# A change to a kernel

A Trainium2 kernel in raw Bass. Each change is traced through the code before it is run; then its result is given, and at the end why.

## The inputs

The reference program's inputs, by name, type and shape:

~~~text
x: float32 [2, 256, 64, 64]
L0_conv_qkv_w: float32 [768, 256]
L0_conv_height_rel: float32 [127, 64]
L0_conv_width_rel: float32 [127, 64]
L0_ffn_gate_w: float32 [256, 8]
L0_ffn_gate_b: float32 [8]
L0_ffn_w1: float32 [8, 256, 1024]
L0_ffn_b1: float32 [8, 1024]
L0_ffn_w2: float32 [8, 1024, 256]
L0_ffn_b2: float32 [8, 256]
~~~

## The kernel

This version passes the check below. Parts that the changes do not touch are left out, as marked.

~~~python
import concourse.bass as bass
from concourse import mybir
from contextlib import ExitStack
F32 = mybir.dt.float32
F16 = mybir.dt.float16
I32 = mybir.dt.int32
U32 = mybir.dt.uint32
ALU = mybir.AluOpType
ACT = mybir.ActivationFunctionType
AX = mybir.AxisListType
P = 128
BATCH, C, SIDE = 2, 256, 64
TOK = SIDE * SIDE
HEADS, DH = 4, 64
KC = C // P
NT = TOK // P
QB = 512
NB = TOK // QB
SUB = QB // P
ROWS = QB // SIDE
UNITS = TOK // (2 * P)
NBUF = 4
VW = 2 * DH + 1
WIN = 2 * SIDE - 1
WINP = SIDE - 1 + P
EXPERTS, FF, CAP = 8, 1024, 1280
TT = BATCH * NT
ST = CAP // P
SLOTS = EXPERTS * CAP
KF = FF // P
CHUNKS = [(0, 4), (4, 3), (7, 3)]
# ... lines 32 to 37 stand in the diff
def halves_in(u, more, more2):
# ... lines 39 to 51 stand in the diff
    def sem(name):
        return ctx.enter_context(nc.semaphore(name))
    XN = sb("XN", [P, KC, TOK], F32)
    T = sb("T", [P, NT, C], F32)
    V = sb("V", [P, HEADS, NT, VW + 1], F16)
    VS = sb("VS", [P, NT, VW + 1], F16)
    QA = sb("QA", [P, TOK], F16)
    QBf = sb("QBf", [P, TOK], F16)
    QC = [sb(f"QC{i}", [P, TOK], F16) for i in range(2)]
    KA = sb("KA", [P, TOK], F16)
    KB = sb("KB", [P, TOK], F16)
    KCC = sb("KCC", [P, TOK], F16)
# ... lines 64 to 69 stand in the diff
    RELL = sb("RELL", [DH, 2, WINP], F16)
    G = sb("G", [P, SUB, SIDE], F32)
    G2 = sb("G2", [P, SUB, SIDE], F32)
    MROW = sb("MROW", [P, SUB], F32)
    MNEG = sb("MNEG", [P, SUB], F32)
    DIAG = sb("DIAG", [P, SUB, P], F16)
# ... lines 76 to 82 stand in the diff
    PVR = sb("PVR", [P, SUB], F32)
    PVO = G2
    EPS6 = sb("EPS6", [P, 1], F32)
    EPS5 = sb("EPS5", [P, 1], F32)
    MV = sb("MV", [P, NT, 2], F32)
    RSTD = sb("RSTD", [P, NT], F32)
    RSTD2 = sb("RSTD2", [P, NT], F32)
    PLF = PL[:].rearrange("p a b n -> p (a b n)").bitcast(F32)
    XNT = QBf[:].bitcast(F32).rearrange("p (a c) -> p a c", a=2 * NG4)
    REL = PLF[0:DH, 0:2 * WINP].rearrange("p (a w) -> p a w", a=2)
# ... lines 93 to 103 stand in the diff
    IE = sb("IE", [P, EXPERTS], F32)
    IDS = sb("IDS", [P, TT], I32)
    LG = sb("LG", [P, NT, EXPERTS], F32)
# ... lines 107 to 119 left out
    s_passed = sem("s_passed")
# ... lines 121 to 127 left out
    s_slots = sem("s_slots")
    s_sc = sem("s_sc")
    s_scd = sem("s_scd")
# ... lines 131 to 146 stand in the diff
    s_qk = sem("s_qk")
    s_qkh = sem("s_qkh")
    s_qkl = sem("s_qkl")
    s_dup = sem("s_dup")
    s_rw = sem("s_rw")
    s_rwh = sem("s_rwh")
    s_rwl = sem("s_rwl")
    s_mx = sem("s_mx")
    s_mxr = sem("s_mxr")
# ... lines 156 to 159 left out
    s_diag = sem("s_diag")
    s_win = sem("s_win")
    s_r = sem("s_r")
    s_rhh = sem("s_rhh")
    s_rhl = sem("s_rhl")
# ... lines 165 to 170 stand in the diff
    s_pvo = sem("s_pvo")
    s_out = sem("s_out")
    s_st = sem("s_st")
    s_mv = sem("s_mv")
    s_ts = sem("s_ts")
    s_tr = sem("s_tr")
    s_tn = sem("s_tn")
    s_tx = sem("s_tx")
    s_te = sem("s_te")
    s_lg = sem("s_lg")
    s_lge = sem("s_lge")
    s_td = sem("s_td")
    s_xd = [sem(f"s_xd{i}") for i in range(2)]
    NCONST = 11
    with nc.Block() as block:
        @block.sync
        def _(sp):
            sp.dma_start(REL[:, 0, 0:WIN], hrt).then_inc(s_const, 16)
            sp.dma_start(REL[:, 1, 0:WIN], wrt).then_inc(s_const, 16)
            sp.dma_start(WV[:], wv.rearrange("(k p) n -> p k n", p=P)).then_inc(s_const, 16)
            sp.dma_start(KA[DH:P, :], onehots[0]).then_inc(s_const, 16)
            sp.dma_start(KB[DH:P, :], onehots[0]).then_inc(s_const, 16)
            sp.dma_start(KCC[DH:P, :], onehots[1]).then_inc(s_const, 16)
            sp.dma_start(IDF[:], ident_h).then_inc(s_const, 16)
            sp.dma_start(GW[:], gate_w.rearrange("(k p) e -> p k e", p=P)).then_inc(s_const, 16)
            sp.dma_start(UT[:], utri).then_inc(s_const, 16)
            sp.dma_start(GB[:], gate_b.partition_broadcast(P)).then_inc(s_const, 16)
            sp.dma_start(IE[:], iota_e).then_inc(s_const, 16)
            sp.wait_ge(s_ones, 1)
# ... lines 200 to 209 stand in the diff
                with sp.Fori(0, HEADS) as h:
                    sp.wait_ge(s_qkl, START + (b * HEADS + h) * NB)
                    sp.dma_start(WH[:], whead[bass.ds(h, 1)].rearrange("o (k p) n -> p (o k) n", p=P)).then_inc(s_wh, 16)
# ... lines 213 to 219 stand in the diff
            sp.wait_ge(s_td, START + BATCH * 16)
            sp.wait_ge(s_zero, 32)
            for i in range(2):
# ... lines 223 to 229 stand in the diff
            nc.gpsimd.memset(EPS5[:], 1e-5)
            nc.gpsimd.memset(V[:, :, :, DH:DH + 1], S16)
            nc.gpsimd.memset(ONE[:], 1.0)
            nc.gpsimd.memset(ONES_T[:], 1.0)
            nc.gpsimd.memset(CNT[:], 0.0)
            nc.gpsimd.memset(ZERO, 0).then_inc(s_ones, 1)
# ... lines 236 to 243 stand in the diff
                    win = bass.ds(j * (-ROWS) + (SIDE - ROWS), 2 * SIDE)
                    nc.gpsimd.tensor_copy(WB[:, 0, 0:2 * SIDE], RELH[:, 0, win])
# ... lines 246 to 251 stand in the diff
                                                 IDW[:, t, :], None, bounds_check=SLOTS - 1, oob_is_err=False)\
                      .then_inc(s_sc, 16)
                pool.wait_ge(s_sc, (b + 1) * (NT * 16))
                pool.sem_inc(s_scd, 1)
            pool.wait_ge(s_sc, TT * 16)
        @block.tensor
        def _(pe):
            mm = nc.tensor.matmul
            def cols(j, size=QB):
                return bass.ds(j * size, size)
            def scores(n, j, jq, u, buf_unit, halves=((), ())):
                bank = 2 * (buf_unit % 2)
                pe.wait_ge(s_e, n * UNITS + buf_unit + NBUF - 1)
                for i in range(2):
                    t = 2 * u + i
                    for d, k in halves[i]:
                        max_half(n + d, j + d, k)
                    out = SP[:, bank + i, :]
                    mm(out, KA[:, t * P:(t + 1) * P], QA[:, cols(jq)], start=True, stop=False)
                    mm(out, KB[:, t * P:(t + 1) * P], QBf[:, cols(jq)], start=False, stop=False)
# ... lines 272 to 278 stand in the diff
                    out = PV[:, ns // 2, (ns % 2) * VW:(ns % 2 + 1) * VW]
                    for i in range(2):
# ... lines 281 to 287 left out
            def max_half(n, j, k):
                pe.wait_ge(s_mxr, n * HALVES + k + 1)
                if k == 0:
                    pe.wait_ge(s_rhl, START + n)
                mm(MX[:, k % 2, :], QA[:, bass.ds(j * QB + (k // 8) * P, P)], KA[:, (k % 8) * QB:(k % 8 + 1) * QB],
                   start=True, stop=True).then_inc(s_mx, 1)
            def height_by_token(n):
                pe.wait_ge(s_mxr, (n + 1) * HALVES + 2)
# ... lines 296 to 301 left out
            def height_minus_max(n):
                pe.wait_ge(s_diag, START + n + 1)
                for ns in range(SUB):
                    mm(MX[:, 1, ns * P:(ns + 1) * P], ONEH[:], DIAG[:, ns, :], start=(ns == 0), stop=False,
                       skip_group_check=True)
                for r in range(ROWS):
                    hi, lo = (WB[:, i, ROWS - 1 - r:ROWS - 1 - r + SIDE] for i in range(2))
                    qh, ql = (QS[:, i, r * SIDE:(r + 1) * SIDE] for i in range(2))
                    out = MX[0:DH, 1, r * SIDE:(r + 1) * SIDE]
                    mm(out, hi, qh, start=False, stop=False, skip_group_check=True)
                    mm(out, lo, qh, start=False, stop=False, skip_group_check=True)
                    last = mm(out, hi, ql, start=False, stop=True, skip_group_check=True)
# ... lines 314 to 361 stand in the diff
                        for w in range(ROWS):
                            col = g * ROWS + w
                            hi, lo = (t[:, 1, SIDE - 1 - col:2 * SIDE - 1 - col] for t in (RELH, RELL))
# ... lines 365 to 367 left out
                            mm(out, lo, qh, start=False, stop=False, skip_group_check=True)
                            last = mm(out, hi, ql, start=False, stop=True, skip_group_check=True)
# ... lines 370 to 383 stand in the diff
                            inner = ([], []) if u == U_CHAIN + 1 else (now[0:1], now[1:2])
                            if u == U_CHAIN and more:
# ... lines 386 to 388 left out
                            elif more:
                                if u == UNITS - 2:
                                    pe.wait_ge(s_rhl, START + n + 2)
# ... lines 392 to 397 left out
                    with pe.Fori(0, NB - 2) as j:
                        block_of(n0 + j, j, True, True)
# ... lines 400 to 416 stand in the diff
                logits(NT - 1)
                pe.wait_ge(s_oh, b + 1)
                oh = OH[:].rearrange("p t e -> p (t e)")
                mm(SP[:, 0, 0:NT * EXPERTS], UT[:], oh, start=True, stop=True)
                mm(SP[:, 1, 0:NT * EXPERTS], ONE[:], oh, start=True, stop=True).then_inc(s_cnt, 1)
        @block.scalar
        def _(act):
            A = nc.scalar.activation
            def exp_unit(n, buf_unit):
# ... lines 426 to 435 stand in the diff
                    last = A(QC[i][DH:DH + 32, bass.ds(j * QB, QB)], MX[32 * i:32 * i + 32, 1, :], ACT.Copy)
                last.then_inc(s_rhh, 1)
            def diagonal(n):
                act.wait_ge(s_rel, 3)
                act.wait_ge(s_r, START + n)
                wait_apart(act, s_mneg, n + 1, s_passed)
                for ns in range(SUB):
                    last = A(DIAG[:, ns, :], IDH[:], ACT.Copy, scale=MNEG[:, ns:ns + 1])
                last.then_inc(s_diag, 1)
            act.wait_ge(s_const, NCONST * 16)
            act.wait_ge(s_ones, 1)
            A(RELH[:], REL[:], ACT.Copy).then_inc(s_rel, 1)
# ... lines 448 to 484 stand in the diff
                        wait_apart(act, s_xd[i], START + b * (NT // NG4 // 2 * 16), s_passed)
                    A(QBf[0:DH, :], QA[0:DH, :], ACT.Copy)
                    A(KCC[0:DH, :], KA[0:DH, :], ACT.Copy)
                    wait_apart(act, s_qkl, START + (hh + 1) * NB, s_passed)
                    A(QC[1][0:DH, :], QC[0][0:DH, :], ACT.Copy).then_inc(s_dup, 1)
# ... lines 490 to 493 left out
                    def block_of(n, j, more):
# ... lines 495 to 501 left out
                        act.wait_ge(s_pv, (n + 1) * UNITS + NBUF)
                        act.wait_ge(s_out, START + n)
                        for i in range(2):
                            last = A(PVS[:, 2 * i:2 * i + 2, :], PV[:, i, 0:2 * VW].rearrange("p (s v) -> p s v", s=2), ACT.Copy)
                        last.then_inc(s_pvs, 1)
# ... lines 507 to 516 stand in the diff
                A(EX[:], LG[:], ACT.Exp).then_inc(s_ex, 1)
# ... lines 518 to 525 stand in the diff
                nc.vector.tensor_reduce(G[:, k // 8, (k % 8) * 8:(k % 8 + 1) * 8],
                                        MX[:, k % 2, :].rearrange("p (h w) -> p h w", w=SIDE), AX.X, ALU.max).then_inc(s_mxr, 1)
            def row_maximum(n):
                dve.wait_ge(s_rh, n + 1)
                rh = MX[:, 0, 0:SUB * (SIDE + 1)].rearrange("p (s w) -> p s w", s=SUB)
                dve.wait_ge(s_mxr, (n + 1) * HALVES + 2)
                nc.vector.scalar_tensor_tensor(G2[0:64], rh[0:64, :, 1:SIDE + 1], S16, G[0:64], ALU.mult, ALU.add)
                nc.vector.scalar_tensor_tensor(G2[64:P], rh[64:P, :, 0:SIDE], S16, G[64:P], ALU.mult, ALU.add).then_inc(s_g2, 1)
                dve.wait_ge(s_g2, n + 1)
                nc.vector.tensor_reduce(MROW[:], G2[:], AX.X, ALU.max).then_inc(s_mrow, 1)
                dve.wait_ge(s_mrow, n + 1)
                dve.wait_ge(s_diag, START + n)
                nc.vector.tensor_scalar(MNEG[:], MROW[:], -1.0 / S16, S16 * SHIFT, ALU.mult, ALU.add).then_inc(s_mneg, 1)
            def height_low(n, j):
                col = bass.ds(j * QB, QB)
                dve.wait_ge(s_rhh, n + 1)
                for i in range(2):
                    last = nc.vector.tensor_tensor(QC[i][DH + 32:P, col], MX[32 * i:32 * i + 32, 1, :], QC[i][DH:DH + 32, col],
                                                   ALU.subtract)
                last.then_inc(s_rhl, 1)
# ... lines 546 to 604 stand in the diff
                        nc.vector.tensor_tensor(PVO[:], PVS[:, :, 0:DH], PVS[:, :, DH + 1:VW], ALU.add).then_inc(s_pvo, 1)
                        dve.wait_ge(s_pvr, n + 1)
# ... lines 607 to 610 left out
                        last.then_inc(s_out, 1)
# ... lines 612 to 628 left out
                    with dve.Fori(1, NB - 2) as j:
                        block_of(n0 + j, j, True, True, True)
                    block_of(n0 + NB - 2, NB - 2, True, False, True)
# ... lines 632 to 654 stand in the diff
                NSTEPS = 18
                def link(ins):
                    ins.then_inc(s_v, 1)
                    steps[0] += 1
                    wait_apart(dve, s_v, b * NSTEPS + steps[0], s_passed)
                def wide(a):
                    return a.unsqueeze(2).broadcast_to([P, NT, EXPERTS])
# ... lines 662 to 664 left out
                wait_apart(dve, s_lge, START + b + 1, s_passed)
# ... lines 666 to 671 left out
                V_.tensor_tensor(OH[:], CA[:], wide(R_("code")), ALU.is_equal).then_inc(s_oh, 1)
                wait_apart(dve, s_ex, b + 1, s_passed)
                link(V_.tensor_reduce(R_("sum"), EX[:], AX.X, ALU.add))
                V_.reciprocal(R_("prob"), R_("sum"))
                wait_apart(dve, s_cnt, b + 1, s_passed)
# ... lines 677 to 690 left out
                wait_apart(dve, s_scd, START + b, s_passed)
                dve.wait_ge(s_ids, 1)
                V_.tensor_copy(SCAT[:], R_("slot"))
                V_.tensor_copy(IDW[:, :, 0], IDS[:, bass.ds(b * NT, NT)])
                V_.tensor_copy(IDW[:, :, 1].bitcast(F32), R_("w"))
# ... lines 696 to 702 stand in the diff
    y_dram = nc.dram_tensor("y_dram", [SLOTS + 1, C], F32, kind="Internal").ap()
# ... lines 704 to 710 stand in the diff
        with ExitStack() as ctx:
            combine(nc, ctx, GATH, y_dram, t_dram, out)
def experts(nc, ctx, ident, w1, b1, w2, b2, xn_dram, slot_tab, y_dram):
    XS, WS, HS = 16.0, 256.0, 16.0
    NXG = 5
    NPC = 8
    PIECE = KC * FF // NPC
    FMAX = 3.4028234663852886e38
    def sbx(name, shape, dt):
        return ctx.enter_context(nc.sbuf_tensor(name, shape, dt))
    def sem(name):
        return ctx.enter_context(nc.semaphore(name))
# ... lines 723 to 731 left out
    TRP, HP, YP = PS[:, 0:2, :], PS[:, 2:5, :], PS[:, 5:8, :]
# ... lines 733 to 753 left out
    s_passed = sem("e_passed")
# ... lines 755 to 772 left out
    with nc.Block() as block:
# ... lines 774 to 828 left out
        def _(pe):
            mm = nc.tensor.matmul
# ... lines 831 to 892 left out
        def piece(buf, par, part, q):
            src, dst = (W1F, W1P[par]) if q < NPC else (W2F, W2P[par])
# ... lines 895 to 897 left out
        def _(act):
            A = nc.scalar.activation
            def split_high(m, par, q):
                act.wait_ge(s_w, (m + 1) * 32)
                act.wait_ge(s_y, m * ST)
                src, dst = piece(None, par, 0, q)
# ... lines 904 to 912 left out
            def turned(mt, par, lo, hi):
                for s in range(lo, hi):
                    act.wait_ge(s_xt, mt * ST + s + 1 + NXG)
                    A(XTH[:, par, :, s * P:(s + 1) * P], TRP[:, s % 2, 0:C].rearrange("p (k n) -> p k n", k=KC), ACT.Copy,
                      scale=XS).then_inc(s_xh, 1)
            def hidden_of(m, par, more):
                for c in range(NCH):
# ... lines 920 to 923 left out
                    for f in range(KF):
                        g = c * KF + f
                        wait_apart(act, s_h, m * HU + g + 1, s_passed)
                        src = HP[:, g % 3, 0:nt * P]
                        bias = B1[:, bass.ds(m, 1), f]
# ... lines 929 to 940 left out
        def _(dve):
            V_ = nc.vector
            def split_low(m, par, q):
                dve.wait_ge(s_wh, m * (2 * NPC) + q + 1)
                src, lo = piece(None, par, 1, q)
                _, hi = piece(None, par, 0, q)
# ... lines 947 to 1004 left out
def combine(nc, ctx, GATH, y_dram, t_dram, out):
# ... lines 1006 to 1008 left out
    def sb(name, shape, dt):
        return ctx.enter_context(nc.sbuf_tensor(name, shape, dt))
    def sem(name):
        return ctx.enter_context(nc.semaphore(name))
# ... lines 1013 to 1018 left out
    s_passed = sem("c_passed")
    s_ic = sem("c_index")
    s_f = sem("c_final")
    with nc.Block() as block:
# ... lines 1023 to 1039 left out
        def _(pool):
            with pool.Fori(0, NG // NBF) as i:
                for b in range(NBF):
                    wait_apart(pool, s_f, START + i * NBF + max(b + 1 - NBF, 0), s_passed)
                    nc.gpsimd.tensor_copy(GATHC[:, b, :], GATH[:, bass.ds((i * NBF + b) * GRP, GRP)]).then_inc(s_ic, 1)
                    wait_apart(pool, s_ic, i * NBF + b + 1, s_passed)
# ... lines 1046 to 1056 left out
def kernel(**inputs):
# ... lines 1058 to 1063 left out
    heads = qkv.reshape(3, HEADS, DH, C)
    col = np.arange(TOK) % SIDE
# ... lines 1066 to 1072 stand in the diff
        "hrt": np.asarray(inputs["L0_conv_height_rel"]).T,
        "wrt": np.asarray(inputs["L0_conv_width_rel"]).T,
        "onehots": (S16 * np.stack([side == col, side % (SIDE // 2) == row % (SIDE // 2)])).astype(np.float16),
        "ident": np.eye(P, dtype=np.float32),
        "utri": np.triu(np.ones((P, P), np.float32), 1),
        "iota_e": np.tile(np.arange(EXPERTS, 0, -1, dtype=np.float32), (P, 1)),
# ... lines 1079 to 1095 left out
~~~

## The check

Each version is built for the chip and then run in the instruction-level simulator with its race detector on. The run must end, and the outputs must be finite and agree with the reference within bounds. A version can fail by a data race, a semaphore race, a deadlock, NaN or inf, wrong values, a read of memory that it has not written, or a refusal by the build. The simulator fills memory that was never written with NaN and refuses most reads of bytes that still belong to an earlier tile.

## Change 1, to the kernel above

~~~diff
--- before.py
+++ after.py
@@ -32,6 +32,8 @@
 S16 = 16.0
 QK = S16 * DH ** -0.5
 SHIFT = 7.0
+POOL_UNITS = UNITS // 4
+VEC_UNITS = UNITS - POOL_UNITS
 HALVES = 2 * UNITS
 AHEAD = 8
 U_CHAIN = 12
@@ -39,13 +41,20 @@
     if u < U_CHAIN:
         return [(1, AHEAD + 2 * u + i) for i in range(2)] if more else []
     return [(2, k) for k in {12: (), 13: (0, 1), 14: (2, 3, 4), 15: (5, 6, 7)}[u]] if more2 else []
+def by_pool(u):
+    return u % 4 == 3
+def vec_index(u):
+    return u - (u + 1) // 4
+assert VEC_UNITS % 2 == 0
 assert AHEAD + 2 * U_CHAIN == HALVES and UNITS == 16
+SG = 8
+NSG = NT // SG
 NG4 = 4
 START = 1
 def wait_apart(eng, sem, count, passed):
     eng.wait_ge(sem, count)
     eng.sem_inc(passed, 1)
-def attention_and_norm(nc, ctx, xc, xt, whead, wv, hrt, wrt, onehots, ident_h, utri, iota_e, gate_w, gate_b, t_dram, xn_dram,
+def attention_and_norm(nc, ctx, xt, whead, wv, hrt, wrt, onehots, ident_h, utri, iota_e, gate_w, gate_b, t_dram, xn_dram,
                        slot_tab, y_dram, GATH):
     def sb(name, shape, dt):
         return ctx.enter_context(nc.sbuf_tensor(name, shape, dt))
@@ -64,6 +73,7 @@
     PH = sb("PH", [P, NBUF, 2, QB], F16)
     PL = sb("PL", [P, NBUF, 2, QB], F16)
     PF = sb("PF", [P, 2, 2, QB], F32)
+    PFP = sb("PFP", [P, 2, QB], F32)
     WH = sb("WH", [P, KC, 2 * DH], F32)
     WV = sb("WV", [P, KC, HEADS * DH], F32)
     RELH = sb("RELH", [DH, 2, WINP], F16)
@@ -76,7 +86,6 @@
     IDH = sb("IDH", [P, P], F16)
     IDF = sb("IDF", [P, P], F32)
     ONEH = sb("ONEH", [P, P], F16)
-    AVG = sb("AVG", [P, P], F32)
     WB = sb("WB", [DH, 2, 2 * P], F16)
     QS = sb("QS", [DH, 2, QB], F16)
     PVS = sb("PVS", [P, SUB, VW], F32)
@@ -93,11 +102,17 @@
     XTT = PLF[:, 2 * C:6 * C].rearrange("p (a c) -> p a c", a=4)
     STAT = PLF[:, 6 * C:6 * C + 6 * NT].rearrange("p (t s) -> p t s", s=6)
     GW = sb("GW", [P, KC, EXPERTS], F32)
-    SQ = PF
-    RS = PH[:, 0:2, :, :].rearrange("p a b n -> p a (b n)").bitcast(F32)
     SP = ctx.enter_context(nc.psum_tensor("SP", [P, 4, 512], F32))
     MX = ctx.enter_context(nc.psum_tensor("MX", [P, 2, 512], F32))
     PV = ctx.enter_context(nc.psum_tensor("PV", [P, 2, 512], F32))
+    def value_bank(i):
+        return MX[:, i % 2, :] if i % 4 < 2 else PV[:, i % 2, :]
+    def pair_banks(k):
+        i = (k // 2) % 3
+        return SP[:, 2 * i:2 * i + 2, :] if i < 2 else MX[:]
+    def ahead_banks(k):
+        i = (k // 2) % 2
+        return SP[:, 2 * i:2 * i + 2, :]
     UT = sb("UT", [P, P], F32)
     ONE = sb("ONE", [P, P], F32)
     GB = sb("GB", [P, EXPERTS], F32)
@@ -131,16 +146,8 @@
     s_const = sem("s_const")
     s_ones = sem("s_ones")
     s_rel = sem("s_rel")
-    s_x = sem("s_x")
     s_t = sem("s_t")
     s_wh = sem("s_wh")
-    s_mean = sem("s_mean")
-    s_cent = sem("s_cent")
-    s_sq = sem("s_sq")
-    s_var = sem("s_var")
-    s_std = sem("s_std")
-    s_rstd = sem("s_rstd")
-    s_xn = sem("s_xn")
     s_vps = sem("s_vps")
     s_vh = sem("s_vh")
     s_vl = sem("s_vl")
@@ -165,6 +172,7 @@
     s_s = sem("s_s")
     s_e = sem("s_e")
     s_pl = sem("s_pl")
+    s_plp = sem("s_plp")
     s_pv = sem("s_pv")
     s_pvs = sem("s_pvs")
     s_pvr = sem("s_pvr")
@@ -200,10 +208,6 @@
             sp.dma_start(slot_tab.rearrange("(p t) w -> p (t w)", p=P), ZERO[:, 0:2 * SLOTS // P]).then_inc(s_zero, 16)
             sp.dma_start(y_dram[SLOTS:SLOTS + 1, :], ZERO[0:1, :].bitcast(F32)).then_inc(s_zero, 16)
             with sp.Fori(0, BATCH) as b:
-                sp.wait_ge(s_qkl, START + b * (HEADS * NB))
-                for k in range(KC):
-                    sp.dma_start(XN[:, k, :], xc[bass.ds(b, 1), k * P:(k + 1) * P, :].rearrange("o p n -> p (o n)"))\
-                      .then_inc(s_x, 16)
                 wait_apart(sp, s_td, START + b * 16, s_passed)
                 sp.wait_ge(s_lge, START + b)
                 sp.dma_start(T[:], xt[bass.ds(b, 1)].rearrange("o (t p) c -> p (o t) c", p=P)).then_inc(s_t, 16)
@@ -213,7 +217,7 @@
                 sp.wait_ge(s_out, START + (b + 1) * (HEADS * NB))
                 sp.dma_start(t_dram[bass.ds(b * NT, NT)].rearrange("t p c -> p t c"), T[:]).then_inc(s_td, 16)
                 for g in range(NT // NG4):
-                    sp.wait_ge(s_tn, b * NT + (g + 1) * NG4)
+                    sp.wait_ge(s_tn, (b * 2 + 1) * NT + (g + 1) * NG4)
                     half = XNT[:, (g % 2) * NG4:(g % 2 + 1) * NG4, :]
                     sp.dma_start(xn_dram[bass.ds(b * NT + g * NG4, NG4)].rearrange("t p c -> p t c"), half)\
                       .then_inc(s_xd[g % 2], 16)
@@ -223,7 +227,6 @@
                 sp.wait_ge(s_xd[i], START + BATCH * (NT // NG4 // 2) * 16)
         @block.gpsimd
         def _(pool):
-            nc.gpsimd.memset(AVG[:], 1.0 / C)
             nc.gpsimd.memset(ONEH[:], 1.0)
             nc.gpsimd.memset(REL[:, :, WIN:WINP], 0.0)
             nc.gpsimd.memset(EPS6[:], 1e-6)
@@ -236,8 +239,7 @@
             nc.gpsimd.iota(IDS[:], [[P, TT]], channel_multiplier=1).then_inc(s_ids, 1)
             pool.wait_ge(s_zero, 32)
             with pool.Fori(0, BATCH) as b:
-                with pool.Fori(0, HEADS) as h, pool.Fori(0, NB) as j:
-                    n = (b * HEADS + h) * NB + j
+                def windows(h, n, j):
                     pool.wait_ge(s_rel, 3)
                     pool.wait_ge(s_dup, b * HEADS + h + 1)
                     wait_apart(pool, s_r, START + n, s_passed)
@@ -246,6 +248,18 @@
                     nc.gpsimd.tensor_copy(WB[:, 1, 0:2 * SIDE], RELL[:, 0, win])
                     nc.gpsimd.tensor_copy(QS[:, 0, :], QA[0:DH, bass.ds(j * QB, QB)])
                     nc.gpsimd.tensor_copy(QS[:, 1, :], QC[0][0:DH, bass.ds(j * QB, QB)]).then_inc(s_win, 1)
+                def low_units(n, lo, hi):
+                    for i in range(lo, hi):
+                        wait_apart(pool, s_e, n * UNITS + 4 * i + 4 + NBUF, s_passed)
+                        nc.gpsimd.tensor_tensor(PL[:, 3, :, :], PFP[:], PH[:, 3, :, :], ALU.subtract).then_inc(s_plp, 1)
+                with pool.Fori(0, HEADS) as h:
+                    n0 = (b * HEADS + h) * NB
+                    windows(h, n0, 0)
+                    with pool.Fori(0, NB - 1) as j:
+                        low_units(n0 + j, 0, 2)
+                        windows(h, n0 + j + 1, j + 1)
+                        low_units(n0 + j, 2, POOL_UNITS)
+                    low_units(n0 + NB - 1, 0, POOL_UNITS)
                 wait_apart(pool, s_slots, START + b + 1, s_passed)
                 for t in range(NT):
                     nc.gpsimd.indirect_dma_start(slot_tab, bass.IndirectOffsetOnAxis(ap=SCAT[:, t:t + 1], axis=0),
@@ -272,7 +286,10 @@
                     last = mm(out, KCC[:, t * P:(t + 1) * P], QC[t // (NT // 2)][:, cols(jq)], start=False, stop=True)
                 last.then_inc(s_s, 1)
             def add_values(n, u):
-                pe.wait_ge(s_pl, n * UNITS + u + 1 + NBUF)
+                if by_pool(u):
+                    pe.wait_ge(s_plp, START + n * POOL_UNITS + u // 4 + 1)
+                else:
+                    pe.wait_ge(s_pl, n * VEC_UNITS + vec_index(u) + 1 + NBUF)
                 if u == 0:
                     pe.wait_ge(s_pvs, START + n)
                 for ns in range(SUB):
@@ -314,48 +331,44 @@
                 last.then_inc(s_r, 1)
             for s, credit in ((s_e, NBUF), (s_pl, NBUF), (s_pv, NBUF), (s_mxr, 2)):
                 pe.sem_inc(s, credit)
-            for s in (s_qkl, s_td, s_lge, s_rhl, s_pvs, s_out, s_te, s_cent, s_rwl, s_r, s_diag, s_xn, s_lg, s_scd, s_slots, *s_xd):
+            for s in (s_qkl, s_td, s_lge, s_rhl, s_pvs, s_out, s_te, s_rwl, s_r, s_diag, s_lg, s_scd, s_slots, s_plp, *s_xd):
                 pe.sem_inc(s, START)
             pe.wait_ge(s_ones, 1)
             pe.wait_ge(s_const, NCONST * 16)
             pe.wait_ge(s_rel, 3)
             with pe.Fori(0, BATCH) as b:
-                pe.wait_ge(s_x, (b + 1) * (16 * KC))
                 wait_apart(pe, s_slots, START + b, s_passed)
-                def mean(c):
-                    pe.wait_ge(s_cent, START + b * NB + max(c - 1, 0))
+                def turn_tile(phase, t):
+                    pe.wait_ge(s_tn, (b * 2 + phase) * NT + t + 1)
+                    pe.wait_ge(s_te, START + (b * 2 + phase) * NT + max(t - 3, 0))
                     for k in range(KC):
-                        last = mm(SP[:, c % 2, :], AVG[:], XN[:, k, c * QB:(c + 1) * QB], start=(k == 0), stop=(k == KC - 1))
-                    last.then_inc(s_mean, 1)
-                mean(0)
-                for c in range(NB):
-                    if c + 1 < NB:
-                        mean(c + 1)
-                    pe.wait_ge(s_sq, b * NB + c + 1)
-                    for k in range(KC):
-                        last = mm(SP[:, 2 + c % 2, :], AVG[:], SQ[:, c % 2, k, :], start=(k == 0), stop=(k == KC - 1))
-                    last.then_inc(s_var, 1)
-                pe.wait_ge(s_xn, START + (b + 1) * NB)
+                        last = nc.tensor.transpose(SP[:, t % 4, k * P:(k + 1) * P], XNT[:, t % (2 * NG4), k * P:(k + 1) * P], IDF[:])
+                    last.then_inc(s_tx, 1)
+                def values(i):
+                    pe.wait_ge(s_te, START + b * (2 * NT) + 2 * i + 2)
+                    if i >= 4:
+                        pe.wait_ge(s_vl, b * (NT // 2) + i - 3)
+                    for t in range(2):
+                        for k in range(KC):
+                            last = mm(value_bank(i)[:, t * C:(t + 1) * C], XN[:, k, (2 * i + t) * P:(2 * i + t + 1) * P], WV[:, k, :],
+                                      start=(k == 0 and t == 0), stop=(k == KC - 1), skip_group_check=True)
+                    last.then_inc(s_vps, 1)
                 for t in range(NT):
-                    if t % 2 == 0 and t // 2 >= 4:
-                        pe.wait_ge(s_vl, b * (NT // 2) + t // 2 - 3)
-                    for k in range(KC):
-                        last = mm(SP[:, (t // 2) % 4, (t % 2) * C:(t % 2 + 1) * C], XN[:, k, t * P:(t + 1) * P], WV[:, k, :],
-                                  start=(k == 0 and t % 2 == 0), stop=(k == KC - 1), skip_group_check=True)
-                    if t % 2:
-                        last.then_inc(s_vps, 1)
+                    turn_tile(0, t)
+                    if t % 2 and t >= 3:
+                        values((t - 3) // 2)
+                values(NT // 2 - 1)
                 wait_apart(pe, s_vl, (b + 1) * (NT // 2), s_passed)
                 with pe.Fori(0, HEADS) as h:
                     hh = b * HEADS + h
                     pe.wait_ge(s_wh, (hh + 1) * 16)
                     wait_apart(pe, s_e, hh * (NB * UNITS) + NBUF, s_passed)
-                    with pe.Fori(0, NB // 4) as i:
-                        for q in range(4):
-                            pe.wait_ge(s_qkl, START + hh * NB + i * 4 + max(q - 3, 0))
-                            for k in range(KC):
-                                last = mm(SP[:, q, :], WH[:, k, :], XN[:, k, cols(i * 4 + q)], start=(k == 0),
-                                          stop=(k == KC - 1))
-                            last.then_inc(s_qk, 1)
+                    for c in range(NB):
+                        pe.wait_ge(s_qkl, START + hh * NB + max(c - 3, 0))
+                        for k in range(KC):
+                            last = mm(SP[:, c % 4, :], WH[:, k, :], XN[:, k, c * QB:(c + 1) * QB], start=(k == 0),
+                                      stop=(k == KC - 1))
+                        last.then_inc(s_qk, 1)
                     wait_apart(pe, s_qkl, START + (hh + 1) * NB, s_passed)
                     for g in range(NB):
                         wait_apart(pe, s_rwl, START + hh * NB + max(g - 3, 0), s_passed)
@@ -370,14 +383,28 @@
                         last.then_inc(s_rw, 1)
                     pe.wait_ge(s_rwl, START + (hh + 1) * NB)
                     n0 = hh * NB
-                    for k in range(HALVES):
-                        max_half(n0, 0, k)
+                    pe.wait_ge(s_rhl, START + n0)
+                    def max_pair(jj, k, banks):
+                        for i in range(2):
+                            last = mm(banks[:, i, :], QA[:, jj * QB + (k // 8) * P:jj * QB + (k // 8 + 1) * P],
+                                      KA[:, (k % 8 + i) * QB:(k % 8 + i + 1) * QB], start=True, stop=True)
+                        last.then_inc(s_mx, 2)
+                    for k in range(0, HALVES, 2):
+                        if k >= 6:
+                            pe.wait_ge(s_mxr, n0 * HALVES + 2 + k - 4)
+                        max_pair(0, k, pair_banks(k))
                     height_by_token(n0)
-                    height_minus_max(n0)
+                    for k in range(0, AHEAD, 2):
+                        if k == AHEAD - 2:
+                            height_minus_max(n0)
+                        if k >= 4:
+                            pe.wait_ge(s_mxr, (n0 + 1) * HALVES + 2 + k - 2)
+                        max_pair(1, k, ahead_banks(k))
                     pe.wait_ge(s_dup, hh + 1)
                     pe.wait_ge(s_rhl, START + n0 + 1)
-                    scores(n0, 0, 0, 0, 0, ([(1, 0), (1, 1)], [(1, 2), (1, 3)]))
-                    scores(n0, 0, 0, 1, 1, ([(1, 4), (1, 5)], [(1, 6), (1, 7)]))
+                    scores(n0, 0, 0, 0, 0)
+                    pe.wait_ge(s_mxr, (n0 + 1) * HALVES + 2 + AHEAD)
+                    scores(n0, 0, 0, 1, 1)
                     def block_of(n, j, more, more2):
                         for u in range(UNITS):
                             now = halves_in(u, more, more2)
@@ -400,17 +427,13 @@
                     block_of(n0 + NB - 2, NB - 2, True, False)
                     block_of(n0 + NB - 1, NB - 1, False, False)
                 def logits(t):
-                    pe.wait_ge(s_te, START + b * NT + t + 1)
+                    pe.wait_ge(s_te, START + (b * 2 + 1) * NT + t + 1)
                     for k in range(KC):
                         last = mm(MX[:, 0, t * EXPERTS:(t + 1) * EXPERTS], XTT[:, t % 4, k * P:(k + 1) * P], GW[:, k, :],
                                   start=(k == 0), stop=(k == KC - 1))
                     last.then_inc(s_lg, 1)
                 for t in range(NT):
-                    pe.wait_ge(s_tn, b * NT + t + 1)
-                    pe.wait_ge(s_te, START + b * NT + max(t - 3, 0))
-                    for k in range(KC):
-                        last = nc.tensor.transpose(SP[:, t % 4, k * P:(k + 1) * P], XNT[:, t % (2 * NG4), k * P:(k + 1) * P], IDF[:])
-                    last.then_inc(s_tx, 1)
+                    turn_tile(1, t)
                     if t >= 2:
                         logits(t - 2)
                 logits(NT - 2)
@@ -426,10 +449,15 @@
                 w = n * UNITS + buf_unit
                 act.wait_ge(s_s, w + 1)
                 act.wait_ge(s_pv, w + 1)
-                act.wait_ge(s_pl, w + NBUF - 1)
+                if by_pool(buf_unit):
+                    wait_apart(act, s_plp, START + n * POOL_UNITS + buf_unit // 4, s_passed)
+                    pf = PFP[:]
+                else:
+                    act.wait_ge(s_pl, n * VEC_UNITS + vec_index(buf_unit) + NBUF - 1)
+                    pf = PF[:, vec_index(buf_unit) % 2, :, :]
                 src = SP[:, 2 * (buf_unit % 2):2 * (buf_unit % 2) + 2, :]
                 A(PH[:, buf_unit % NBUF, :, :], src, ACT.Exp, scale=1.0 / (S16 * S16))
-                A(PF[:, buf_unit % 2, :, :], src, ACT.Exp, scale=1.0 / (S16 * S16)).then_inc(s_e, 1)
+                A(pf, src, ACT.Exp, scale=1.0 / (S16 * S16)).then_inc(s_e, 1)
             def height_high(n, j):
                 wait_apart(act, s_r, START + n + 1, s_passed)
                 for i in range(2):
@@ -448,37 +476,35 @@
             A(IDH[:], IDF[:], ACT.Copy).then_inc(s_rel, 1)
             act.wait_ge(s_zero, 32)
             with act.Fori(0, BATCH) as b:
-                def square(c):
-                    wait_apart(act, s_cent, START + b * NB + c + 1, s_passed)
-                    A(SQ[:, c % 2, :, :], XN[:, :, c * QB:(c + 1) * QB], ACT.Square).then_inc(s_sq, 1)
-                square(0)
-                for c in range(NB):
-                    if c + 1 < NB:
-                        if c:
-                            act.wait_ge(s_var, b * NB + c)
-                        square(c + 1)
-                    act.wait_ge(s_var, b * NB + c + 1)
-                    act.wait_ge(s_xn, START + b * NB + max(c - 1, 0))
-                    A(RS[:, c % 2, :], SP[:, 2 + c % 2, :], ACT.Sqrt, bias=EPS6[:]).then_inc(s_std, 1)
-                for i in range(NT // 2):
+                def root(phase, eps):
+                    for g in range(NSG):
+                        act.wait_ge(s_mv, (b * 2 + phase) * NSG + g + 1)
+                        A(RSTD[:, g * SG:(g + 1) * SG], MV[:, g * SG:(g + 1) * SG, 1], ACT.Sqrt, bias=eps[:]).then_inc(s_ts, 1)
+                root(0, EPS6)
+                def value_high(i):
                     act.wait_ge(s_vps, b * (NT // 2) + i + 1)
                     for t in range(2):
-                        last = A(V[:, :, 2 * i + t, 0:DH], SP[:, i % 4, t * C:(t + 1) * C].rearrange("p (h d) -> p h d", h=HEADS),
+                        last = A(V[:, :, 2 * i + t, 0:DH], value_bank(i)[:, t * C:(t + 1) * C].rearrange("p (h d) -> p h d", h=HEADS),
                                  ACT.Copy, scale=S16)
                     last.then_inc(s_vh, 1)
+                for t in range(NT):
+                    act.wait_ge(s_tx, b * (2 * NT) + t + 1)
+                    A(XN[:, :, t * P:(t + 1) * P], SP[:, t % 4, 0:C].rearrange("p (k n) -> p k n", k=KC), ACT.Copy).then_inc(s_te, 1)
+                    if t % 2 and t >= 5:
+                        value_high((t - 5) // 2)
+                value_high(NT // 2 - 2)
+                value_high(NT // 2 - 1)
                 with act.Fori(0, HEADS) as h:
                     hh = b * HEADS + h
-                    with act.Fori(0, NB // 4) as i:
-                        for q in range(4):
-                            col = bass.ds((i * 4 + q) * QB, QB)
-                            wait_apart(act, s_qk, hh * NB + i * 4 + q + 1, s_passed)
-                            A(QA[0:DH, col], SP[0:DH, q, :], ACT.Copy, scale=S16)
-                            A(KA[0:DH, col], SP[DH:P, q, :], ACT.Copy, scale=QK).then_inc(s_qkh, 1)
-                    with act.Fori(0, NB // 4) as i:
-                        for q in range(4):
-                            wait_apart(act, s_rw, hh * NB + i * 4 + q + 1, s_passed)
-                            A(QA[DH:P, :].rearrange("p (h w) -> p w h", w=SIDE)[:, bass.ds((i * 4 + q) * ROWS, ROWS), :],
-                              SP[0:DH, q, :].rearrange("p (w h) -> p w h", w=ROWS), ACT.Copy).then_inc(s_rwh, 1)
+                    for c in range(NB):
+                        col = slice(c * QB, (c + 1) * QB)
+                        act.wait_ge(s_qk, hh * NB + c + 1)
+                        A(QA[0:DH, col], SP[0:DH, c % 4, :], ACT.Copy, scale=S16)
+                        A(KA[0:DH, col], SP[DH:P, c % 4, :], ACT.Copy, scale=QK).then_inc(s_qkh, 1)
+                    for g in range(NB):
+                        act.wait_ge(s_rw, hh * NB + g + 1)
+                        A(QA[DH:P, :].rearrange("p (h w) -> p w h", w=SIDE)[:, g * ROWS:(g + 1) * ROWS, :],
+                          SP[0:DH, g % 4, :].rearrange("p (w h) -> p w h", w=ROWS), ACT.Copy).then_inc(s_rwh, 1)
                     n0 = hh * NB
                     A(VS[:, :, 0:VW], V[:, bass.ds(h, 1), :, 0:VW].rearrange("p o t v -> p (o t) v"), ACT.Copy)
                     for i in range(2):
@@ -507,10 +533,9 @@
                     with act.Fori(0, NB - 1) as j:
                         block_of(n0 + j, j, True)
                     block_of(n0 + NB - 1, NB - 1, False)
-                act.wait_ge(s_mv, b + 1)
-                A(RSTD[:], MV[:, :, 1], ACT.Sqrt, bias=EPS5[:]).then_inc(s_ts, 1)
+                root(1, EPS5)
                 for t in range(NT):
-                    act.wait_ge(s_tx, b * NT + t + 1)
+                    act.wait_ge(s_tx, b * (2 * NT) + NT + t + 1)
                     act.wait_ge(s_lg, START + b * NT + max(t - 3, 0))
                     A(XTT[:, t % 4, :], SP[:, t % 4, 0:C], ACT.Copy).then_inc(s_te, 1)
                 act.wait_ge(s_sh, b + 1)
@@ -518,8 +543,10 @@
         @block.vector
         def _(dve):
             def low_unit(n, buf_unit):
+                if by_pool(buf_unit):
+                    return
                 dve.wait_ge(s_e, n * UNITS + buf_unit + 1 + NBUF)
-                nc.vector.tensor_tensor(PL[:, buf_unit % NBUF, :, :], PF[:, buf_unit % 2, :, :], PH[:, buf_unit % NBUF, :, :],
+                nc.vector.tensor_tensor(PL[:, buf_unit % NBUF, :, :], PF[:, vec_index(buf_unit) % 2, :, :], PH[:, buf_unit % NBUF, :, :],
                                         ALU.subtract).then_inc(s_pl, 1)
             def reduce_half(n, k):
                 dve.wait_ge(s_mx, n * HALVES + k + 1)
@@ -546,59 +573,75 @@
             dve.wait_ge(s_rel, 1)
             nc.vector.tensor_tensor(RELL[:], REL[:], RELH[:], ALU.subtract).then_inc(s_rel, 1)
             with dve.Fori(0, BATCH) as b:
-                def centre(c):
-                    dve.wait_ge(s_mean, b * NB + c + 1)
-                    for k in range(KC):
-                        col = slice(c * QB, (c + 1) * QB)
-                        last = nc.vector.tensor_tensor(XN[:, k, col], XN[:, k, col], SP[:, c % 2, :], ALU.subtract)
-                    last.then_inc(s_cent, 1)
-                centre(0)
-                for c in range(NB):
-                    if c + 1 < NB:
-                        centre(c + 1)
-                    dve.wait_ge(s_std, b * NB + c + 1)
-                    nc.vector.reciprocal(RS[:, c % 2, :], RS[:, c % 2, :]).then_inc(s_rstd, 1)
-                    dve.wait_ge(s_rstd, b * NB + c + 1)
-                    for k in range(KC):
-                        col = slice(c * QB, (c + 1) * QB)
-                        last = nc.vector.tensor_tensor(XN[:, k, col], XN[:, k, col], RS[:, c % 2, :], ALU.mult)
-                    last.then_inc(s_xn, 1)
-                for i in range(NT // 2):
+                def token_norm(phase, after):
+                    m = b * 2 + phase
+                    def stats(g):
+                        for t in range(g * SG, (g + 1) * SG):
+                            last = nc.vector.bn_stats(STAT[:, t, :], T[:, t, :])
+                        last.then_inc(s_st, 1)
+                        wait_apart(dve, s_st, m * NSG + g + 1, s_passed)
+                        for t in range(g * SG, (g + 1) * SG):
+                            last = nc.vector.bn_aggr(MV[:, t, :], STAT[:, t, :])
+                        last.then_inc(s_mv, 1)
+                    stats(0)
+                    for g in range(NSG):
+                        if g + 1 < NSG:
+                            stats(g + 1)
+                        dve.wait_ge(s_ts, m * NSG + g + 1)
+                        nc.vector.reciprocal(RSTD2[:, g * SG:(g + 1) * SG], RSTD[:, g * SG:(g + 1) * SG]).then_inc(s_tr, 1)
+                        wait_apart(dve, s_tr, m * NSG + g + 1, s_passed)
+                        for t in range(g * SG, (g + 1) * SG):
+                            if phase and t % NG4 == 0:
+                                i = t // NG4
+                                dve.wait_ge(s_xd[i % 2], START + (b * (NT // NG4 // 2) + i // 2) * 16)
+                            dve.wait_ge(s_te, START + m * NT + max(t - 2 * NG4 + 1, 0))
+                            nc.vector.tensor_scalar(XNT[:, t % (2 * NG4), :], T[:, t, :], MV[:, t, 0:1], RSTD2[:, t:t + 1],
+                                                    ALU.subtract, ALU.mult).then_inc(s_tn, 1)
+                            after(t)
+                def value_low(i):
                     dve.wait_ge(s_vh, b * (NT // 2) + i + 1)
                     for t in range(2):
                         last = nc.vector.scalar_tensor_tensor(
-                            V[:, :, 2 * i + t, DH + 1:VW], SP[:, i % 4, t * C:(t + 1) * C].rearrange("p (h d) -> p h d", h=HEADS),
+                            V[:, :, 2 * i + t, DH + 1:VW], value_bank(i)[:, t * C:(t + 1) * C].rearrange("p (h d) -> p h d", h=HEADS),
                             S16, V[:, :, 2 * i + t, 0:DH], ALU.mult, ALU.subtract)
                     last.then_inc(s_vl, 1)
+                def value_low_after(t):
+                    if t % 2 and t >= 7:
+                        value_low((t - 7) // 2)
                 dve.wait_ge(s_t, (b + 1) * 16)
                 for i in range(2):
                     wait_apart(dve, s_xd[i], START + b * (NT // NG4 // 2 * 16), s_passed)
+                token_norm(0, value_low_after)
+                for i in range(NT // 2 - 3, NT // 2):
+                    value_low(i)
                 with dve.Fori(0, HEADS) as h:
                     hh = b * HEADS + h
-                    with dve.Fori(0, NB // 4) as i:
-                        for q in range(4):
-                            col = bass.ds((i * 4 + q) * QB, QB)
-                            dve.wait_ge(s_qkh, hh * NB + i * 4 + q + 1)
-                            nc.vector.scalar_tensor_tensor(QC[0][0:DH, col], SP[0:DH, q, :], S16, QA[0:DH, col], ALU.mult, ALU.subtract)
-                            nc.vector.scalar_tensor_tensor(KB[0:DH, col], SP[DH:P, q, :], QK, KA[0:DH, col], ALU.mult,
-                                                           ALU.subtract).then_inc(s_qkl, 1)
-                    with dve.Fori(0, NB // 4) as i:
-                        for q in range(4):
-                            def wide(t):
-                                return t[DH:P, :].rearrange("p (h w) -> p w h", w=SIDE)[:, bass.ds((i * 4 + q) * ROWS, ROWS), :]
-                            dve.wait_ge(s_rwh, hh * NB + i * 4 + q + 1)
-                            nc.vector.tensor_tensor(wide(QBf), SP[0:DH, q, :].rearrange("p (w h) -> p w h", w=ROWS), wide(QA),
-                                                    ALU.subtract).then_inc(s_rwl, 1)
+                    for c in range(NB):
+                        col = slice(c * QB, (c + 1) * QB)
+                        dve.wait_ge(s_qkh, hh * NB + c + 1)
+                        nc.vector.scalar_tensor_tensor(QC[0][0:DH, col], SP[0:DH, c % 4, :], S16, QA[0:DH, col], ALU.mult,
+                                                       ALU.subtract)
+                        nc.vector.scalar_tensor_tensor(KB[0:DH, col], SP[DH:P, c % 4, :], QK, KA[0:DH, col], ALU.mult,
+                                                       ALU.subtract).then_inc(s_qkl, 1)
+                    for g in range(NB):
+                        def wide(t):
+                            return t[DH:P, :].rearrange("p (h w) -> p w h", w=SIDE)[:, g * ROWS:(g + 1) * ROWS, :]
+                        dve.wait_ge(s_rwh, hh * NB + g + 1)
+                        nc.vector.tensor_tensor(wide(QBf), SP[0:DH, g % 4, :].rearrange("p (w h) -> p w h", w=ROWS), wide(QA),
+                                                ALU.subtract).then_inc(s_rwl, 1)
                     n0 = hh * NB
-                    for k in range(HALVES):
-                        reduce_half(n0, k)
+                    def reduce_pair(n, k, banks):
+                        dve.wait_ge(s_mx, n * HALVES + k + 2)
+                        nc.vector.tensor_reduce(G[:, k // 8, (k % 8) * 8:(k % 8 + 2) * 8],
+                                                banks.rearrange("p a (h w) -> p (a h) w", w=SIDE), AX.X, ALU.max).then_inc(s_mxr, 2)
+                    for k in range(0, HALVES, 2):
+                        reduce_pair(n0, k, pair_banks(k))
                     row_maximum(n0)
-                    height_low(n0, 0)
-                    for k in range(AHEAD // 2):
-                        reduce_half(n0 + 1, k)
+                    for k in range(0, AHEAD, 2):
+                        if k == AHEAD - 2:
+                            height_low(n0, 0)
+                        reduce_pair(n0 + 1, k, ahead_banks(k))
                     low_unit(n0, 0)
-                    for k in range(AHEAD // 2, AHEAD):
-                        reduce_half(n0 + 1, k)
                     def attention_out(n, j):
                         dve.wait_ge(s_pvs, START + n + 1)
                         nc.vector.reciprocal(PVR[:], PVS[:, :, DH]).then_inc(s_pvr, 1)
@@ -632,23 +675,7 @@
                     block_of(n0 + NB - 1, NB - 1, False, False, True)
                     attention_out(n0 + NB - 1, NB - 1)
                 dve.wait_ge(s_out, START + (b + 1) * (HEADS * NB))
-                for t in range(NT):
-                    last = nc.vector.bn_stats(STAT[:, t, :], T[:, t, :])
-                last.then_inc(s_st, 1)
-                wait_apart(dve, s_st, b + 1, s_passed)
-                for t in range(NT):
-                    last = nc.vector.bn_aggr(MV[:, t, :], STAT[:, t, :])
-                last.then_inc(s_mv, 1)
-                dve.wait_ge(s_ts, b + 1)
-                nc.vector.reciprocal(RSTD2[:], RSTD[:]).then_inc(s_tr, 1)
-                wait_apart(dve, s_tr, b + 1, s_passed)
-                for t in range(NT):
-                    g = t // NG4
-                    if t % NG4 == 0:
-                        dve.wait_ge(s_xd[g % 2], START + (b * (NT // NG4 // 2) + g // 2) * 16)
-                    dve.wait_ge(s_te, START + b * NT + max(t - 2 * NG4 + 1, 0))
-                    nc.vector.tensor_scalar(XNT[:, t % (2 * NG4), :], T[:, t, :], MV[:, t, 0:1], RSTD2[:, t:t + 1],
-                                            ALU.subtract, ALU.mult).then_inc(s_tn, 1)
+                token_norm(1, lambda t: None)
                 dve.wait_ge(s_lg, START + (b + 1) * NT)
                 nc.vector.tensor_copy(LG[:].rearrange("p t e -> p (t e)"), MX[:, 0, 0:NT * EXPERTS]).then_inc(s_lge, 1)
                 steps = [0]
@@ -696,7 +723,7 @@
                 link(V_.tensor_copy(GATH[:, bass.ds(b * NT, NT)], R_("slot")))
                 V_.tensor_copy(R_("rel"), R_("w")).then_inc(s_slots, 1)
                 assert steps[0] == NSTEPS
-def build(nc, xc, xt, whead, wv, hrt, wrt, onehots, ident, utri, iota_e, gate_w, gate_b, w1, b1, w2, b2, out):
+def build(nc, xt, whead, wv, hrt, wrt, onehots, ident, utri, iota_e, gate_w, gate_b, w1, b1, w2, b2, out):
     t_dram = nc.dram_tensor("t_dram", [TT, P, C], F32, kind="Internal").ap()
     xn_dram = nc.dram_tensor("xn_dram", [TT, P, C], F32, kind="Internal").ap()
     slot_tab = nc.dram_tensor("slot_tab", [SLOTS, 2], I32, kind="Internal").ap()
@@ -704,7 +731,7 @@
     with ExitStack() as keep:
         GATH = keep.enter_context(nc.sbuf_tensor("GATH", [P, TT], I32))
         with ExitStack() as ctx:
-            attention_and_norm(nc, ctx, xc, xt, whead, wv, hrt, wrt, onehots, ident, utri, iota_e, gate_w, gate_b, t_dram,
+            attention_and_norm(nc, ctx, xt, whead, wv, hrt, wrt, onehots, ident, utri, iota_e, gate_w, gate_b, t_dram,
                                xn_dram, slot_tab, y_dram, GATH)
         with ExitStack() as ctx:
             experts(nc, ctx, ident, w1, b1, w2, b2, xn_dram, slot_tab, y_dram)
@@ -1066,7 +1093,6 @@
     row = np.arange(TOK) // SIDE
     side = np.arange(SIDE)[:, None]
     arrays = {
-        "xc": x,
         "xt": x.transpose(0, 2, 1),
         "whead": heads[:2].transpose(1, 3, 0, 2).reshape(HEADS, C, 2 * DH),
         "wv": heads[2].transpose(2, 0, 1).reshape(C, HEADS * DH),
~~~

### Trace

1. Hunks in order.
 - Constants: POOL_UNITS=4, VEC_UNITS=12, `by_pool`, `vec_index`, SG=8, NSG=NT//SG=4; `xc` dropped.
 - SBUF: PFP added (4096 B per partition); AVG (512 B), SQ and RS removed.
 - PSUM views: `value_bank` (MX, PV), `pair_banks` (SP, MX), `ahead_banks` (SP).
 - Semaphores: s_x and s_mean to s_xn removed; s_plp added.
 - SP queue: XN load removed; s_tn count becomes `(b*2+1)*NT+...`.
 - Pool: `windows` and `low_units`, the latter reading PFP and PH[3] and writing PL[3].
 - PE: `add_values` waits; start credits; `turn_tile`, `values`, unrolled QK, `max_pair`, `logits`.
 - ACT: `exp_unit` with PFP; `root`, XN evacuation, `value_high`, unrolled QK.
 - DVE: `low_unit` skips pool units; `token_norm` in two phases, `value_low`, `reduce_pair`.
 - Host: `xc` array removed.

2. Numbering of the split units. `vec_index` gives u=0,1,2 → 0,1,2; u=4,5,6 → 3,4,5; u=12,13,14 → 9,10,11; u=16 → 12. Twelve per block, with no gap across blocks. `exp_unit` waits `s_pl >= n*12 + v + 3`; with credit 4 that means v-1 vector units are finished past the block base, which frees PF[v%2], last used by v-2. PE waits for `+1+NBUF`, which is unit v itself. The counts close.

3. Pool units. Pool waits `s_e >= n*16 + 4*i + 4 + NBUF`. For i=0 that is unit 3 plus credit 4; for i=3, unit 15. ACT, before overwriting PFP for buf_unit 7 of block 0, waits `s_plp >= START + 1`, so unit 3's subtraction is done. PE for u=15 waits `START + n*4 + 4`. The START credit is in the PE list. PL[3] is reused only after `act.wait_ge(s_pv, w + 1)`, with credit 4, and the s_e that follows. The operands are all in SBUF, legal for GpSimd.

4. Could `windows` in the middle of the pool's stream block units? `windows(h, n0+j+1, j+1)` sits between pool units 7 and 11 and waits `s_r >= START+n+1`, raised by `height_minus_max(n)`. For block n0 that runs before its scores. WB and QS are therefore free and the wait can be met.

5. Aliases. PL slot 3 in fp32 elements is 1536 to 2047; STAT is 1536 to 1727. Phase 0 reads STAT in `bn_aggr`, whose s_mv leads to ACT and everything after, so pool unit 3 comes later. Phase 1 writes STAT after `s_out >= START+(b+1)*32`, which follows PE's reads of PL. XNT on QBf is protected in batch 1 by the two s_xd waits before `token_norm(0, ...)`. These close.

6. Phase 0 on DVE, batch 0, in program order. `stats(0)` raises s_mv to 1. Then g=0: `if g + 1 < NSG: stats(g + 1)` raises s_mv to 2. `dve.wait_ge(s_ts, 1)` needs ACT's first root. Reciprocal follows, then t=0..7. For t=7 `s_te >= START + max(0,0)` holds by the credit, and s_tn reaches 8. Then `after(7)` runs: `if t % 2 and t >= 7: value_low((t - 7) // 2)`, that is `value_low(0)`, which begins with `dve.wait_ge(s_vh, b * (NT // 2) + i + 1)`, s_vh >= 1.

7. Who raises s_vh? Only `value_high` on ACT: `last.then_inc(s_vh, 1)`. PE's credit loops cover s_e, s_pl, s_pv, s_mxr and the START list; s_vh is in neither. So the question is whether ACT can reach `value_high(0)` while DVE stands at t=7.

8. ACT, batch 0: `root(0, EPS6)` comes before the tile loop. It runs `for g in range(NSG)` over all four groups, each with `act.wait_ge(s_mv, (b * 2 + phase) * NSG + g + 1)`.
 - g=0 needs s_mv 1: met.
 - g=1 needs 2: met, s_ts is 2.
 - g=2 needs 3. The third increment comes from `stats(2)`, which DVE calls at the head of its g=1 trip, after `after(7)` returns.

 s_mv has no credit. ACT therefore stops at g=2 with s_mv = 2.

9. Could another engine free either? PE transposes tiles 0 to 3: tile 3 needs s_te >= START + 0. It raises s_tx to 4. Since t=3 is odd, it then enters `values(0)`, which waits `s_te >= START + 2`. In phase 0 of batch 0, s_te is raised past the START credit only by ACT's XN evacuation, after `root`. PE stops too. SP and Pool raise neither s_mv, s_vh nor s_te. The cycle is DVE (s_vh) → ACT (s_mv 3) → DVE.

10. Is the hang dependent on timing? ScalarE and VectorE queues are strict FIFO by the Trainium skill's PSUM page, and a later `stats(2)` cannot pass the wait before it. Every schedule stops there. Even without `value_low(0)`, the g=0 tiles alone would pass, but t=8 waits `s_te >= START + 1` after `stats(2)` only; ACT would then still want s_mv 4 for g=3, and DVE calls `stats(3)` only in its g=2 trip. The same cycle exists a second time.

11. Phase 1 for comparison: `after` is empty, yet t=8 in g=1 needs s_te one past the phase base, while ACT's `root(1, EPS5)` still waits for `stats(3)`. That is a further instance of the same fault, never reached.

12. Remaining places, briefly.
 - `value_bank(i)`: i=0,1 go to MX banks, i=2,3 to PV banks; reuse at i≥4 waits for s_vl i-3, enough.
 - `max_pair` at k=6 returns to SP pair 0 and waits s_mxr 2+2, so the pair k=0 is reduced.
 - `max_pair(1, 4)` waits for two halves of the next block; pair 0 is free.
 - `scores` unit 1 waits for all AHEAD halves, so SP banks 2 and 3 are free.
 - s_tn for the xn_dram stores counts phase 0's 32 tiles.

13. Space. PFP adds 4096 B and AVG frees 512 B. Several tensors stand in lines left out, so the total cannot be formed; the printed large ones already come close to 208 KiB, so a refusal for space stays possible but unshown.

14. Weighing. The only fault the printed lines establish is the circular wait between DVE's `value_low(0)` and ACT's four-group `root(0, EPS6)`. It is met in batch 0 before any attention work and holds on every schedule. The forecast is a deadlock; a space refusal is the remaining alternative.

Verdict before the run: it deadlocks (chance of passing: 3 in 100).

### Result

The version deadlocked.

~~~text
DeadlockException: Deadlock detected!
simulate(): machine quiescent with 32 timeline(s) still parked — deadlock:
  core 0 I-11453: parked on SemWait { wait: SyncWait { sync_type: semaphore, id: 121, ant_name: Some("s_qkl"), wait_mode: sem_ge_reg, wait_value: None, wait_reg: Some("SP_tmp_96") }, receive_overhead_ns: 0 }
  core 0 I-11465: parked on SemWait { wait: SyncWait { sync_type: semaphore, id: 122, ant_name: Some("s_dup"), wait_mode: sem_ge_reg, wait_value: None, wait_reg: Some("Pool_tmp_232") }, receive_overhead_ns: 8 }
  core 0 I-3305: parked on SemWait { wait: SyncWait { sync_type: semaphore, id: 147, ant_name: Some("s_mv"), wait_mode: sem_ge_reg, wait_value: None, wait_reg: Some("Activation_tmp_3302") }, receive_overhead_ns: 8 }
  core 0 I-4333: parked on SemWait { wait: SyncWait { sync_type: semaphore, id: 117, ant_name: Some("s_vh"), wait_mode: sem_ge_reg, wait_value: None, wait_reg: Some("DVE_tmp_4330") }, receive_overhead_ns: 7 }
[cut]
~~~

## Trying a fix

Steps 6 to 9 found this fault, and step 11 its phase 1 copy: the message parks Activation on `s_mv` and DVE on `s_vh`. Mending ScalarE's order keeps DVE's grouping: each `root` group moves into both tile loops, just before it is needed.

~~~diff
--- before.py
+++ after.py
@@ -477,9 +477,8 @@
             act.wait_ge(s_zero, 32)
             with act.Fori(0, BATCH) as b:
-                def root(phase, eps):
-                    for g in range(NSG):
-                        act.wait_ge(s_mv, (b * 2 + phase) * NSG + g + 1)
-                        A(RSTD[:, g * SG:(g + 1) * SG], MV[:, g * SG:(g + 1) * SG, 1], ACT.Sqrt, bias=eps[:]).then_inc(s_ts, 1)
-                root(0, EPS6)
+                def root(phase, eps, g):
+                    act.wait_ge(s_mv, (b * 2 + phase) * NSG + g + 1)
+                    A(RSTD[:, g * SG:(g + 1) * SG], MV[:, g * SG:(g + 1) * SG, 1], ACT.Sqrt, bias=eps[:]).then_inc(s_ts, 1)
+                root(0, EPS6, 0)
                 def value_high(i):
                     act.wait_ge(s_vps, b * (NT // 2) + i + 1)
@@ -489,4 +488,6 @@
                     last.then_inc(s_vh, 1)
                 for t in range(NT):
+                    if t % SG == 0 and t // SG + 1 < NSG:
+                        root(0, EPS6, t // SG + 1)
                     act.wait_ge(s_tx, b * (2 * NT) + t + 1)
                     A(XN[:, :, t * P:(t + 1) * P], SP[:, t % 4, 0:C].rearrange("p (k n) -> p k n", k=KC), ACT.Copy).then_inc(s_te, 1)
@@ -534,6 +535,8 @@
                         block_of(n0 + j, j, True)
                     block_of(n0 + NB - 1, NB - 1, False)
-                root(1, EPS5)
+                root(1, EPS5, 0)
                 for t in range(NT):
+                    if t % SG == 0 and t // SG + 1 < NSG:
+                        root(1, EPS5, t // SG + 1)
                     act.wait_ge(s_tx, b * (2 * NT) + NT + t + 1)
                     act.wait_ge(s_lg, START + b * NT + max(t - 3, 0))
~~~

At t=0 `root` needs only `stats(1)`. At t=8 it needs `stats(2)`, behind `value_low(0)`, whose `value_high(0)` ScalarE issues after t=5. At t=16 it needs `stats(3)`, behind `value_low(4)`, whose `value_high(4)` follows t=13. Phase 1 closes likewise. No count or allocation changes, and the build already succeeded. The remaining risk is a race or wrong value in the attention part, which the hang hid; several of its lines are left out. Chance of passing: 80 in 100.

The patched version passed the check.

The pass confirms that ACT now gets through both phases, with later root groups issued inside the tile loops; it was not run on a chip. This cures the circular wait, and keeps DVE's grouped statistics and the merged value work. "each `root` group moves into both tile loops" is not exact: `root(0, EPS6, 0)` and `root(1, EPS5, 0)` stay before them, and groups 1 to 3 are issued a whole group ahead of the tiles that use them, not just before. No run tested the phase 1 hunk alone.

## Why change 1 failed

The deciding rule comes from the code: an engine must not wait for an increment that another engine issues only after a wait which needs a later instruction of the first. Before the change, DVE issued all its `bn_aggr` calls with no wait on ACT between them, raised `s_mv` once, and ACT took one root before its tile loop. The Trainium skill states that the ScalarE and VectorE queues are strict FIFO, so a chip would hang too (not run).

The trace in hindsight. Steps 6 to 9 decided it. Steps 10 and 11 also hold on the point that the cycle has further instances: without `value_low(0)`, t=8 still waits for one evacuation, and ACT still needs `stats(3)`. The patched version has neither instance, since it interleaves both phases. Step 13's space doubt rested on left-out lines; the failing version reached the simulator, which settles it. That run says nothing of the pool-unit and bank checks of steps 3 and 12, since it issued no matmul of `values(0)` and never reached the attention blocks; the patched version, which leaves those lines alone, supports them.

To carry over. When two engines exchange increments group by group, walk both instruction orders together, with any other chain that runs between them, and check that neither side waits for a later group's increment before giving what the other needs to reach that group.
